# A change to a kernel

A Trainium2 kernel in raw Bass. Each change is traced through the code before it is run; then its result is given, and at the end why.

## The inputs

From the reference program:

~~~python
kernel_name = 'mk_decoder_postln_d4_seqx_r8_d4c26f'
~~~

The reference program's inputs, by name, type and shape:

~~~text
x: float32 [64, 64, 256]
ctx_2048: float32 [64, 64, 256]
mask_1xSxS2_ff0: float32 [1, 64, 64]
L0_attn_q_w: float32 [256, 256]
L0_attn_q_b: float32 [256]
L0_attn_k_w: float32 [16, 256]
L0_attn_k_b: float32 [16]
L0_attn_v_w: float32 [16, 256]
L0_attn_v_b: float32 [16]
L0_attn_o_w: float32 [256, 256]
L0_attn_o_b: float32 [256]
L0_ffn_wq_gate: int32 [704, 256]
L0_ffn_s_gate: float32 [704]
L0_ffn_wq_up: int32 [704, 256]
L0_ffn_s_up: float32 [704]
L0_ffn_wq_down: int32 [256, 704]
L0_ffn_s_down: float32 [256]
L1_attn_Wq: float32 [256, 2048]
L1_attn_bq: float32 [2048]
L1_attn_Wk: float32 [256, 128]
L1_attn_bk: float32 [128]
L1_attn_Wv: float32 [256, 128]
L1_attn_bv: float32 [128]
L1_attn_Wo: float32 [2048, 256]
L1_attn_bo: float32 [256]
L1_xattn_gamma: float32 []
L1_ffn_W_g: float32 [1024, 256]
L1_ffn_W_u: float32 [1024, 256]
L1_ffn_W_d: float32 [256, 1024]
L2_attn_w_qkv: float32 [768, 256]
L2_attn_w_swiglu: float32 [2048, 256]
L2_attn_w_out: float32 [256, 1024]
L2_xattn_w: float32 [256]
L2_xattn_u: float32 [256]
L2_ffn_weight: bfloat16 [256, 256]
L2_ffn_bias: bfloat16 [256]
L3_attn_Wq: float32 [256, 2048]
L3_attn_Wk: float32 [256, 2048]
L3_attn_Wv: float32 [256, 2048]
L3_attn_Wproj: float32 [2048, 256]
L3_attn_q_rms_w: float32 [128]
L3_attn_k_rms_w: float32 [128]
L3_attn_subln_w: float32 [128]
L3_xattn_Wq: float32 [256, 2048]
L3_xattn_bq: float32 [2048]
L3_xattn_Wk: float32 [256, 512]
L3_xattn_bk: float32 [512]
L3_xattn_Wv: float32 [256, 512]
L3_xattn_bv: float32 [512]
L3_xattn_Wo: float32 [2048, 256]
L3_xattn_qn_w: float32 [128]
L3_xattn_kn_w: float32 [128]
L3_ffn_w_fc: float32 [1024, 256]
L3_ffn_w_proj: float32 [256, 1024]
~~~

## The kernel

This version passes the check below. Parts that the changes do not touch are left out, as marked.

~~~python
import numpy as np
import concourse.bass as bass
from concourse import mybir
from contextlib import ExitStack
F32 = mybir.dt.float32
BF16 = mybir.dt.bfloat16
FP8 = mybir.dt.float8e4
I32 = mybir.dt.int32
ACT = mybir.ActivationFunctionType
ALU = mybir.AluOpType
AX = mybir.AxisListType
P = 128
D = 256
DH = D // P
SEQ = 64
# ... lines 16 to 19 left out
        self.sem, self.base, self.per = sem, base, per
    def at(self, t, k):
        assert t.index >= 0
        return self.base + self.per * t.index + k
    def all(self, t):
        return self.at(t, self.per)
# ... lines 26 to 28 left out
    def sem(self, t):
        return self.sems[t.index % len(self.sems)]
    def all(self, t):
        n = len(self.sems)
        return self.bases[t.index % n] + self.per * (t.index // n + 1)
class Once:
    def __init__(self, sem, base, n):
        self.sem, self.base, self.n = sem, base, n
    def at(self, k):
        return self.base + k
# ... lines 39 to 41 left out
class Tile:
    def __init__(self, index):
        self.index = index
    def __sub__(self, n):
        return Tile(self.index - n)
def begun(t):
    return t.index >= 0
def first(t):
    return t.index == 0
class Plan:
    def __init__(self, nc, ins, out, ctx):
        self.nc, self.ins, self.out, self.ctx = nc, ins, out, ctx
        self.NT = ins["x"].shape[0] * SEQ // P
# ... lines 55 to 57 left out
        self.slot = ""
# ... lines 59 to 65 left out
        at = self.totals[self.slot + name]
        self.totals[self.slot + name] += n
        return at
    def steps(self, name, per=1):
        return Steps(self._sem(name), self._claim(name, per * self.NT), per)
    def transfers(self, name, dmas, buffers=2):
        names = [f"{name}_{i}" for i in range(buffers)]
        sems = [self._sem(n) for n in names]
        bases = [self._claim(n, 16 * dmas * ((self.NT + buffers - 1 - i) // buffers)) for i, n in enumerate(names)]
        return Transfers(sems, bases, 16 * dmas)
    def once(self, name, n=1):
        return Once(self._sem(name), self._claim(name, n), n)
# ... lines 78 to 96 left out
    last = max(lag for together in phases for lag, _ in together)
# ... lines 98 to 113 left out
class Stage:
# ... lines 115 to 117 left out
        self.p, self.nc, self.NT = plan, plan.nc, plan.NT
# ... lines 119 to 139 left out
    def load(self, tensor, source):
        self.loads.append((tensor, source))
# ... lines 142 to 146 left out
    def wait_x(self, eng, t):
        if self.source_stage is not None:
            steps = self.source_stage.x_new
            eng.wait_ge(steps.sem, steps.all(t))
# ... lines 151 to 158 left out
    def head_act(self, act, t, s, bank, last_use):
# ... lines 160 to 162 left out
        self.nc.scalar.copy(self.xT[s][:], bank[:, 0:D].rearrange("p (h c) -> p h c", h=DH)).then_inc(self.xT_ready.sem, 1)
# ... lines 164 to 206 left out
        self.wait, self.steps, self.t, self.k = wait, steps, t, 0
# ... lines 208 to 213 left out
class CausalAttention(Stage):
    H, HD, G = 16, 16, 2
    def __init__(self, plan, weights, source):
# ... lines 217 to 238 left out
        self.mx = wk("max", [P, H])
# ... lines 240 to 245 left out
        B = p.bank
        self.bT, self.bA, self.bP, self.bO, self.bY = B[0], B[1], (B[4], B[5]), B[6], B[7]
        self.bS = p.ps[:, 2:4, :]
        st = p.steps
        self.projected = st("projected")
        self.q_ready = st("q_ready", 4)
        self.scored = st("scored")
        self.maxed = st("maxed", 2)
        self.exped = st("exped", 2)
# ... lines 255 to 262 left out
        self.zeroed = p.once("zeroed", 1)
    def setup_pool(self, pool):
        pool.memset(self.pr[:], 0.0).then_inc(self.zeroed.sem, 1)
# ... lines 266 to 268 left out
    def p0_pe(self, pe, t, s):
# ... lines 270 to 287 left out
        for _ in range(3):
            yield
        pe.wait_ge(self.q_ready.sem, self.q_ready.at(t, 3))
        if begun(t - 1):
            pe.wait_ge(self.maxed.sem, self.maxed.all(t - 1))
# ... lines 293 to 298 left out
        last.then_inc(self.scored.sem, 1)
# ... lines 300 to 302 left out
    def p0_dve(self, dve, t, s):
# ... lines 304 to 308 left out
        if begun(t - 1):
            dve.wait_ge(self.scored.sem, self.scored.all(t - 1))
# ... lines 311 to 319 left out
    def p1_dve(self, dve, t, s):
        v = self.nc.vector
        S = self.bS.rearrange("p g (h k) -> p (g h) k", k=SEQ)
        dve.wait_ge(self.scored.sem, self.scored.all(t))
        v.tensor_reduce(self.mx[:], S, AX.X, ALU.max).then_inc(self.maxed.sem, 1)
        dve.wait_ge(self.maxed.sem, self.maxed.at(t, 1))
        if begun(t - 1):
            dve.wait_ge(self.exped.sem, self.exped.all(t - 1))
        v.tensor_tensor(self.sc[:], S, self.mx[:].unsqueeze(2).to_broadcast([P, self.H, SEQ]), ALU.subtract).then_inc(self.maxed.sem, 1)
    def p1_act(self, act, t, s):
        for _ in range(4):
            yield
        if first(t):
            act.wait_ge(self.zeroed.sem, self.zeroed.done)
        act.wait_ge(self.maxed.sem, self.maxed.all(t))
        if begun(t - 1):
            act.wait_ge(self.p_turned.sem, self.p_turned.all(t - 1))
        for b in (0, 1):
            rows = slice(b * SEQ, (b + 1) * SEQ)
            self.nc.scalar.activation(self.pr[rows, :, b, :], self.sc[rows], ACT.Exp, scale=self.HD ** -0.5).then_inc(self.exped.sem, 1)
# ... lines 340 to 380 left out
    def p2_act(self, act, t, s):
        for c in range(4):
# ... lines 383 to 387 left out
            self.nc.scalar.copy(self.pT[c % 2][:], self.bP[c % 2].rearrange("p (h c) -> p h c", h=4)).then_inc(self.p_copied.sem, 1)
# ... lines 389 to 393 left out
        self.nc.scalar.copy(self.oT[:], self.bY[:, D:2 * D].rearrange("p (h c) -> p h c", h=DH)).then_inc(self.oT_ready.sem, 1)
# ... lines 395 to 420 left out
class ChannelAttention(Stage):
# ... lines 422 to 426 left out
        wk, p, st = self.work, plan, plan.steps
# ... lines 428 to 435 left out
        self.scored = st("scored")
        self.maxed = st("maxed", 2)
        self.exped = st("exped", 4)
        self.cn_ready = st("cn_ready", 2)
        self.zeroed = p.once("zeroed", 1)
        self.SCALE = D ** -0.5
    def setup_pool(self, pool):
        for n in range(self.LOADED):
            last = pool.memset(self.c[n][:], 0.0)
        last.then_inc(self.zeroed.sem, 1)
    def p0_sp(self, sp, t, s):
        if first(t):
            sp.wait_ge(self.zeroed.sem, self.zeroed.done)
        n = t.index % self.LOADED
        if begun(t - self.LOADED):
            sp.wait_ge(self.scored.sem, self.scored.all(t - self.LOADED))
# ... lines 452 to 456 left out
    def score_pe(self, pe, t, s):
# ... lines 458 to 465 left out
        last.then_inc(self.scored.sem, 1)
    def max_dve(self, dve, t, s):
        v = self.nc.vector
        dve.wait_ge(self.scored.sem, self.scored.all(t))
        if begun(t - 2):
            dve.wait_ge(self.exped.sem, self.exped.all(t - 2))
        v.tensor_reduce(self.nm[s][:], self.bS[s].rearrange("p b (e d) -> p (b e) d", e=DH), AX.X, ALU.max, negate=True).then_inc(self.maxed.sem, 1)
        dve.wait_ge(self.maxed.sem, self.maxed.at(t, 1))
        v.tensor_scalar(self.nms[s][:], self.nm[s][:], self.SCALE, None, ALU.mult).then_inc(self.maxed.sem, 1)
    def exp_act(self, act, t, s):
        act.wait_ge(self.maxed.sem, self.maxed.all(t))
# ... lines 477 to 516 left out
class IntegerFFN(Stage):
# ... lines 518 to 522 left out
        wk, st = self.work, plan.steps
# ... lines 524 to 536 left out
        self.made = st("made", self.CH); self.gated = st("gated", self.CH); self.hidden = st("hidden", self.CH)
        self.zeroed = p.once("zeroed", 3); self.dequantised = p.once("dequantised", 4)
    def setup_pool(self, pool):
        full, rest = self.HID // P, self.HID % P
        for k, w in enumerate((self.wg[:, :, self.HID:], self.wu[:, :, self.HID:], self.wd[rest:, full, :])):
            pool.memset(w, 0.0).then_inc(self.zeroed.sem, 1)
            pool.wait_ge(self.zeroed.sem, self.zeroed.at(k + 1))
    def setup_dve(self, dve):
# ... lines 545 to 555 left out
        v.scalar_tensor_tensor(w, w.bitcast(I32), -128.0, self.sd[0:rest, :], ALU.add, ALU.mult).then_inc(self.dequantised.sem, 1)
    def p0_pe(self, pe, t, s):
        self.head_pe(pe, t, s, self.bT)
        pe.wait_ge(self.xT_ready.sem, self.xT_ready.all(t))
        if first(t):
            pe.wait_ge(self.dequantised.sem, self.dequantised.done)
            pe.wait_ge(self.zeroed.sem, self.zeroed.done)
        for c in range(self.CH):
# ... lines 564 to 571 left out
            last.then_inc(self.made.sem, 1)
    def p0_act(self, act, t, s):
        self.head_act(act, t, s, self.bT, self.made)
    def p1_act(self, act, t, s):
        for c in range(self.CH):
            act.wait_ge(self.made.sem, self.made.at(t, c + 1))
# ... lines 578 to 604 left out
class SharedHeadAttention(Stage):
    HQ, HD = 16, 128
    VALUES = 6
    def __init__(self, plan, weights, source):
        super().__init__(plan, weights, source)
        p, wk, st = plan, self.work, plan.steps
# ... lines 611 to 623 left out
        two = lambda label, shape: [wk(f"{label}{s}", shape) for s in (0, 1)]
# ... lines 625 to 629 left out
        B = p.bank
        self.bT, self.bA, self.bS, self.bP, self.bO, self.bY = B[0], (B[1], B[2]), B[3], B[4], B[5], (B[6], B[7])
        self.projected = st("projected"); self.q_ready = st("q_ready", 2); self.v_ready = st("v_ready"); self.scored = st("scored")
        self.maxed = st("maxed"); self.exped = st("exped"); self.p_ready = st("o_ready", 2)
        self.p_turned = st("p_turned"); self.p_copied = st("p_copied"); self.weighed = st("weighed"); self.oT_ready = st("oT_ready")
        self.xb_ready = st("xb_ready")
        self.wo_ready = p.once("dequantised", 1)
    def setup_dve(self, dve):
        dve.wait_ge(self.loaded.sem, self.loaded.done)
        self.nc.vector.tensor_reduce(self.wo_sum[:], self.wo[:].rearrange("p h n -> p n h"), AX.X, ALU.add).then_inc(self.wo_ready.sem, 1)
# ... lines 640 to 646 left out
    def turn_act(self, act, t, s):
# ... lines 648 to 650 left out
        self.nc.scalar.copy(self.xT[s][:], self.bT[:, 0:D].rearrange("p (h c) -> p h c", h=DH)).then_inc(self.xT_ready.sem, 1)
# ... lines 652 to 665 left out
    def bias_dve(self, dve, t, s):
        v = self.nc.vector
        dve.wait_ge(self.projected.sem, self.projected.all(t))
        if begun(t - 2):
            dve.wait_ge(self.scored.sem, self.scored.all(t - 2))
        v.tensor_scalar(self.kT[s][:], self.bA[s][:, 0:P], self.bk[:, 0:1], 1.0 / self.HD, ALU.add, ALU.mult).then_inc(self.q_ready.sem, 1)
        v.tensor_scalar(self.vT[s][:], self.bA[s][:, P:2 * P], self.bv[:, 0:1], None, ALU.add).then_inc(self.q_ready.sem, 1)
    def values_act(self, act, t, s):
# ... lines 674 to 677 left out
        self.nc.scalar.copy(self.v[n][:], self.bA[s][:, 2 * P:3 * P]).then_inc(self.v_ready.sem, 1)
    def score_pe(self, pe, t, s):
# ... lines 680 to 684 left out
        nc.tensor.matmul(self.bS[:, 0:P], self.p.ident_bf[:], self.mask[:], start=False, stop=True).then_inc(self.scored.sem, 1)
    def max_dve(self, dve, t, s):
        dve.wait_ge(self.scored.sem, self.scored.all(t))
        if begun(t - 2):
            dve.wait_ge(self.exped.sem, self.exped.all(t - 2))
        self.nc.vector.tensor_reduce(self.nm[s][:], self.bS[:, 0:P], AX.X, ALU.max, negate=True).then_inc(self.maxed.sem, 1)
    def exp_act(self, act, t, s):
        act.wait_ge(self.maxed.sem, self.maxed.all(t))
        if begun(t - 2):
            act.wait_ge(self.p_ready.sem, self.p_ready.all(t - 2))
        self.nc.scalar.activation(self.e[s][:], self.bS[:, 0:P], ACT.Exp, bias=self.nm[s][:, 0:1],
# ... lines 696 to 711 left out
    def copy_probs_act(self, act, t, s):
# ... lines 713 to 715 left out
        self.nc.scalar.copy(self.pT[s][:], self.bP[:, 0:P]).then_inc(self.p_copied.sem, 1)
    def weigh_pe(self, pe, t, s):
# ... lines 718 to 721 left out
        self.nc.tensor.matmul(self.bO[:, 0:P], self.v[t.index % self.VALUES][:], self.pT[s][:], start=True, stop=True).then_inc(self.weighed.sem, 1)
    def out_act(self, act, t, s):
# ... lines 724 to 726 left out
        self.nc.scalar.activation(self.oT[s][:], self.bO[:, 0:P], ACT.Identity, bias=self.bv[:, 0:1]).then_inc(self.oT_ready.sem, 1)
# ... lines 728 to 743 left out
    def programs(self):
        return {
            "pe": [(6, self.out_pe), (5, self.weigh_pe), (4, self.turn_probs_pe), (2, self.score_pe), (1, self.project_pe), (0, self.turn_pe)],
            "act": [(5, self.out_act), (4, self.copy_probs_act), (2, self.values_act), (2, self.exp_act), (0, self.turn_act)],
            "dve": [(7, self.sum_dve), (3, self.normalise_dve), (2, self.max_dve), (1, self.bias_dve), (7, self.tail_scale)],
            "pool": [(7, self.tail_pool), (6, self.bias_x_pool)],
            "sp": [],
# ... lines 751 to 767 stand in the diff
        nc = self.nc
        self.scratch = [nc.dram_tensor(f"parts_{n}", [NT, 3, self.TOK, self.HEADS, D], BF16, kind="Internal").ap() for n in ("context", "x")]
        self.src = [wk(f"context{s}", [P, D]) for s in (0, 1)]
        self.parts = [[wk(f"parts{i}{s}", [P, 3, D], BF16) for s in (0, 1)] for i in (0, 1)]
        self.rest = [wk(f"rest{i}", [P, 2, D]) for i in (0, 1)]
        self.kq = [[wk(f"stack{i}{n}", [P, self.HEADS, D], BF16) for n in range(self.STACK_BUFFERS)] for i in (0, 1)]
        self.cT = [wk(f"contextT{s}", [P, DH, P]) for s in (0, 1)]
        self.va = [wk(f"values{s}", [P, DH, self.HEADS, 32]) for s in (0, 1)]
        self.mx = [wk(f"neg_max{s}", [P, DH, self.HEADS]) for s in (0, 1)]
        self.m1, self.m2 = wk("neg_max_rest1", [P, DH, self.HEADS]), wk("neg_max_rest2", [P, DH, self.HEADS])
        self.m3 = wk("neg_max_parts", [P, DH, 4, 32], BF16)
        self.mT = [wk(f"neg_maxT{s}", [P, D], BF16) for s in (0, 1)]
        self.e = [wk(f"exps{n}", [P, DH, D]) for n in range(8)]
# ... lines 781 to 804 stand in the diff
    def stack(self, i, t):
        return self.kq[i][t.index % self.STACK_BUFFERS]
    def source_sp(self, sp, t, s):
        if begun(t - 2):
            sp.wait_ge(self.split[0].sem, self.split[0].at(t - 2, 2))
        sp.dma_start(self.src[s][:], self.p.ctx_tiles[:, t.index, :]).then_inc(self.src_ready.sem(t), 16)
    def parts_sp(self, sp, t, s):
# ... lines 812 to 823 left out
    def split_parts(self, eng, i, t, s, x):
        link = Links(eng.wait_ge, self.split[i], t)
        part, rest = self.parts[i][s], self.rest[i]
        link(eng.tensor_copy(part[:, 0, :], x))
        link(eng.tensor_tensor(rest[:, 0, :], x, part[:, 0, :], ALU.subtract))
        link(eng.tensor_copy(part[:, 1, :], rest[:, 0, :]))
        link(eng.tensor_tensor(rest[:, 1, :], rest[:, 0, :], part[:, 1, :], ALU.subtract))
        link(eng.tensor_copy(part[:, 2, :], rest[:, 1, :]))
        link.close()
    def stack_sp(self, sp, t, s):
        if first(t):
            sp.wait_ge(self.zeroed.sem, self.zeroed.done)
        sp.wait_ge(self.parted.sem(t), self.parted.all(t))
        if begun(t - self.STACK_BUFFERS):
            sp.wait_ge(self.scored.sem, self.scored.all(t - self.STACK_BUFFERS))
        for i, stacks in enumerate(self.STACKS):
            source = self.scratch[i][t.index].rearrange("j d h c -> j d (h c)")
            for row, blocks, part, step in stacks:
                parts = source[part:part + blocks] if step or blocks == 1 else source[part:part + 1].to_broadcast([blocks, self.TOK, self.HEADS * D])
                rows = self.stack(i, t)[self.TOK * row:self.TOK * (row + blocks), :, :]
                sp.dma_start(rows.rearrange("p h c -> p (h c)"), parts).then_inc(self.stacked.sem(t), 16)
        if begun(t - 2):
            sp.wait_ge(self.v_ready.sem, self.v_ready.all(t - 2))
# ... lines 847 to 869 stand in the diff
        m3 = lambda j: self.m3[:, :, j, 0:self.HEADS]
        dve.wait_ge(self.maxed.sem, self.maxed.all(t))
        if begun(t - 1):
            dve.wait_ge(self.m_turned.sem, self.m_turned.all(t - 1))
        v.tensor_copy(m3(0), self.mx[s][:]).then_inc(self.m_split.sem, 1)
        yield
        dve.wait_ge(self.m_split.sem, self.m_split.at(t, 1))
        v.tensor_tensor(self.m1[:], self.mx[s][:], m3(0), ALU.subtract).then_inc(self.m_split.sem, 1)
        dve.wait_ge(self.m_split.sem, self.m_split.at(t, 2))
        v.tensor_copy(m3(1), self.m1[:]).then_inc(self.m_split.sem, 1)
        yield
        dve.wait_ge(self.m_split.sem, self.m_split.at(t, 3))
# ... lines 882 to 904 stand in the diff
            pool.wait_ge(self.weighed.sem, self.weighed.all(t - 2))
        va = self.va[s][:].rearrange("p l (g r) m -> p l g r m", r=4)
        cT = self.cT[s][:].rearrange("p l (g r d) -> p l g r d", r=4, d=self.TOK)
        for r in range(4):
            pool.tensor_copy(va[:, :, :, r, self.TOK * r:self.TOK * (r + 1)], cT[:, :, :, r, :]).then_inc(self.v_ready.sem, 1)
    @staticmethod
    def head_of(n):
        r, g = divmod(n, 4)
        return 4 * g + r
    def score(self, pe, t, s, n):
# ... lines 915 to 931 stand in the diff
        if r == 0:
            pe.wait_ge(self.v_ready.sem, self.v_ready.all(t))
            if begun(t - 2):
                pe.wait_ge(self.o_read.sem, self.o_read.all(t - 2))
        for part in range(4):
            l, ones = divmod(part, 2)
            for g in range(4):
                n = 4 * r + g
                left = self.ones[:, r, :] if ones else self.va[s][:, l, self.head_of(n), :]
                out = self.bO[s][32 * g:32 * g + 32, ones * D:(ones + 1) * D]
# ... lines 942 to 944 left out
    def score_pe(self, pe, t, s):
        for tick in range(self.STEP):
            if tick >= self.SCORES_FROM:
                self.score(pe, t, s, tick - self.SCORES_FROM)
            for r in range(4):
                if tick == self.SCORES_FROM + 4 * r + 5:
                    self.weigh(pe, t, s, r)
            yield
    def score_late_pe(self, pe, t, s):
        for tick in range(self.STEP):
            n = tick + self.STEP - self.SCORES_FROM
            if n < self.HEADS:
                self.score(pe, t, s, n)
            for r in range(4):
                if tick + self.STEP == self.SCORES_FROM + 4 * r + 5:
                    self.weigh(pe, t, s, r)
            yield
    def exp(self, act, t, n):
        act.wait_ge(self.scored.sem, self.scored.at(t, n + 1))
        if n % 4 == 0:
            if n >= 8:
# ... lines 966 to 972 stand in the diff
            if tick >= self.SCORES_FROM:
                self.exp(act, t, tick - self.SCORES_FROM)
            yield
    def exp_late_act(self, act, t, s):
        for tick in range(self.SCORES_FROM):
            self.exp(act, t, tick + self.STEP - self.SCORES_FROM)
            yield
    def out_dve(self, dve, t, s):
        v = self.nc.vector
        for _ in range(9):
            yield
        dve.wait_ge(self.weighed.sem, self.weighed.all(t))
        v.reciprocal(self.rd[:], self.bO[s][:, D:2 * D]).then_inc(self.o_read.sem, 1)
        yield
        dve.wait_ge(self.o_read.sem, self.o_read.at(t, 1))
        v.scalar_tensor_tensor(self.on[s][:], self.bO[s][:, 0:D], self.gamma[:, 0:1], self.rd[:], ALU.mult, ALU.mult).then_inc(self.o_read.sem, 1)
        yield
        dve.wait_ge(self.o_read.sem, self.o_read.all(t))
        v.tensor_tensor(self.r[s][:], self.on[s][:], self.p.x_all[:, t.index, :], ALU.add).then_inc(self.summed.sem, 1)
        yield
        dve.wait_ge(self.summed.sem, self.summed.at(t, 1))
        v.bn_stats(self.stats[s][:], self.r[s][:]).then_inc(self.summed.sem, 1)
        yield
        dve.wait_ge(self.summed.sem, self.summed.at(t, 2))
        v.bn_aggr(self.mv[s][:], self.stats[s][:]).then_inc(self.mv_ready.sem, 1)
        yield
        yield
        self.tail_scale(dve, t, s)
    def programs(self):
        return {
            "pe": [[(5, self.score_late_pe), (4, self.score_pe), (4, self.turn_max_pe), (3, self.max_pe)]],
# ... lines 1004 to 1010 stand in the diff
    HT = HID // P
    EPS = 1e-8
    def common(self):
        p, wk, st = self.p, self.work, self.p.steps
        self.n_stats = [wk(f"in_stats{s}", [P, 6]) for s in (0, 1)]
# ... lines 1016 to 1022 left out
        B = p.bank
        self.bT, self.bG, self.bU, self.bP, self.bY = B[0], (B[1], B[2]), (B[3], B[4]), (B[5], B[6]), B[7]
        self.n_summed = st("n_summed")
        self.n_mv_ready = st("n_mv_ready"); self.n_ve_ready = st("n_ve_ready"); self.n_rstd_ready = st("n_rstd_ready")
        self.made = st("made", 2); self.hidden = st("hidden", 2)
        self.h_turned = st("p_turned", 2); self.h_copied = st("p_copied", 2)
        self.eps_set = self.p.once("eps_set", 1)
# ... lines 1030 to 1052 left out
    def down_act(self, act, t, s):
        for c in (0, 1):
# ... lines 1055 to 1057 left out
            self.nc.scalar.copy(self.hT[:, 4 * c:4 * c + 4, :], self.bP[c].rearrange("p (j c) -> p j c", j=4)).then_inc(self.h_copied.sem, 1)
# ... lines 1059 to 1067 left out
class QuantisedFFN(NormedTernaryFFN):
    EPS, MAGIC = 1e-8, 1.5 * 2.0 ** 23
    def __init__(self, plan, weights, source):
        super().__init__(plan, weights, source)
        p, wk, st, H = plan, self.work, plan.steps, self.HID
# ... lines 1073 to 1091 left out
        self.ternary = p.once("dequantised", 6)
# ... lines 1093 to 1103 left out
    def p0_dve(self, dve, t, s):
# ... lines 1105 to 1108 left out
        link(v.tensor_reduce(self.amax[:], self.xn[:], AX.X, ALU.max, apply_absolute_value=True))
# ... lines 1110 to 1120 left out
    def p0_pe(self, pe, t, s):
        turned = self.bT.bitcast(BF16)
# ... lines 1123 to 1125 left out
        for h in range(DH):
            last = self.nc.tensor.transpose(turned[:, h * P:(h + 1) * P], self.xi[s][:, h * P:(h + 1) * P], self.p.ident_bf[:])
        last.then_inc(self.x_turned.sem, 1)
    def p0_act(self, act, t, s):
        act.wait_ge(self.x_turned.sem, self.x_turned.all(t))
        if begun(t - 2):
            act.wait_ge(self.made.sem, self.made.all(t - 2))
        self.nc.scalar.copy(self.xiT[s][:], self.bT.bitcast(BF16)[:, 0:D].rearrange("p (h c) -> p h c", h=DH)).then_inc(self.xT_ready.sem, 1)
    def p1_pe(self, pe, t, s):
# ... lines 1135 to 1137 left out
        for c in (0, 1):
# ... lines 1139 to 1143 left out
            last.then_inc(self.made.sem, 1)
    def p1_act(self, act, t, s):
        for c in (0, 1):
            act.wait_ge(self.made.sem, self.made.at(t, c + 1))
# ... lines 1148 to 1167 left out
class BitLinearFFN(NormedTernaryFFN):
# ... lines 1169 to 1171 left out
        p, wk, st, H = plan, self.work, plan.steps, self.HID
# ... lines 1173 to 1180 left out
        self.rows = wk("row_sums", [P, 2]); self.gam = wk("gamma", [P, 2]); self.thr = wk("threshold", [P, 2]); self.nthr = wk("neg_threshold", [P, 2])
# ... lines 1182 to 1221 left out
    def setup_pe(self, pe):
        pe.wait_ge(self.ternary.sem, self.ternary.at(2))
        pe.wait_ge(self.ones_set.sem, self.ones_set.done)
        self.nc.tensor.matmul(self.bT[:, 0:2], self.ones[:], self.rows[:], start=True, stop=True).then_inc(self.total.sem, 1)
# ... lines 1226 to 1254 left out
    def p1_pe(self, pe, t, s):
        pe.wait_ge(self.xT_ready.sem, self.xT_ready.all(t))
        for c in (0, 1):
# ... lines 1258 to 1261 left out
            last.then_inc(self.made.sem, 1)
    def p1_act(self, act, t, s):
        for c in (0, 1):
            act.wait_ge(self.made.sem, self.made.at(t, c + 1))
# ... lines 1266 to 1298 left out
class CumulativeAttention(Stage):
# ... lines 1300 to 1303 left out
    def __init__(self, plan, weights, source):
        super().__init__(plan, weights, source)
        p, wk, st = plan, self.work, plan.steps
# ... lines 1307 to 1330 left out
        B = p.bank
# ... lines 1332 to 1335 left out
        self.one, self.one_ready = wk("one", [P, 1]), p.once("zeroed", 1)
        self.projected = st("projected"); self.squared = st("squared", 3); self.scales = st("scales", 7)
        self.exped = st("exped", 2); self.weighted = st("weighted", 1); self.summed_up = st("scored")
        self.e1_ready = st("e1_ready"); self.y_steps = st("o_ready", 3); self.y_turned = st("o_turned"); self.yT_ready = st("oT_ready")
        self.made = st("made", self.CH); self.gated = st("gated", self.CH); self.hidden = st("hidden", 2 * self.CH)
# ... lines 1341 to 1378 left out
        wait = lambda sem, value: pool.wait_ge(sem, value)
# ... lines 1380 to 1393 left out
    def exp_act(self, act, t, s):
# ... lines 1395 to 1398 left out
        self.nc.scalar.activation(self.ww[:, 1, :], self.bQ[:, D:], ACT.Exp, scale=self.rr[s][:, 1:2]).then_inc(self.exped.sem, 1)
        self.nc.scalar.activation(self.eq[:], self.bQ[:, 0:D], ACT.Exp, scale=self.nrq[s][:, 0:1]).then_inc(self.exped.sem, 1)
# ... lines 1401 to 1429 left out
    def turn_y_act(self, act, t, s):
        act.wait_ge(self.y_turned.sem, self.y_turned.all(t))
        if begun(t - 2):
            act.wait_ge(self.made.sem, self.made.all(t - 2))
        self.nc.scalar.copy(self.yT[s][:], self.bZ[:, 0:D].rearrange("p (h c) -> p h c", h=DH)).then_inc(self.yT_ready.sem, 1)
    def gate_pe(self, c):
        def go(pe, t, s):
# ... lines 1437 to 1447 left out
            last.then_inc(self.made.sem, 1)
        return go
    def gate_act(self, c):
        def go(act, t, s):
            act.wait_ge(self.made.sem, self.made.at(t, c + 1))
# ... lines 1453 to 1488 left out
        four, two = range(4), range(2)
# ... lines 1490 to 1498 left out
class DecayedAttention(Stage):
# ... lines 1500 to 1504 left out
    def __init__(self, plan, weights, source):
        super().__init__(plan, weights, source)
        p, wk, st, R, T1 = plan, self.work, plan.steps, self.R, SEQ + 1
# ... lines 1508 to 1524 left out
        B = p.bank
# ... lines 1526 to 1530 left out
        self.zeroed = p.once("zeroed", 8); self.set_up = p.once("set_up", 4)
    def setup_pool(self, pool):
        fill = [(t[:], self.NEG) for t in (self.wseq, *self.kb)] + [(t[:], 0.0) for t in (self.a2, self.b2, self.ev2, self.pb, self.qb)]
        for t, value in fill:
            pool.memset(t, value).then_inc(self.zeroed.sem, 1)
    def setup_dve(self, dve):
        dve.wait_ge(self.loaded.sem, self.loaded.done)
        dve.wait_ge(self.zeroed.sem, self.zeroed.done)
# ... lines 1539 to 1556 left out
    def turn_x_act(self, act, t, s):
        if first(t):
            act.wait_ge(self.zeroed.sem, self.zeroed.done)
# ... lines 1560 to 1562 left out
        self.nc.scalar.copy(self.kb[s][:, :, 1:], self.bT[:, 0:D].rearrange("p (r t) -> p r t", r=self.R)).then_inc(self.xT_ready.sem, 1)
# ... lines 1564 to 1585 left out
    def exp_act(self, act, t, s):
# ... lines 1587 to 1591 left out
        for h in range(DH):
            at = slice(2 * h, 2 * h + 2)
            ac.activation(self.a2[:, at, 1:], self.d2[s][:, at, :], ACT.Exp, bias=self.w[:, h:h + 1]).then_inc(self.exped.sem, 1)
        ac.activation(self.b2[:, :, 1:], self.k2[s][:], ACT.Exp).then_inc(self.exped.sem, 1)
        ac.activation(self.ae[:], self.dd[s][:], ACT.Exp).then_inc(self.exped.sem, 1)
# ... lines 1597 to 1627 left out
    def turn_y_pe(self, pe, t, s):
# ... lines 1629 to 1631 left out
        pe.wait_ge(self.xT_ready.sem, self.xT_ready.all(Tile(min(t.index + 1, self.NT - 1))))
# ... lines 1633 to 1642 left out
        at = self.FIRST
# ... lines 1644 to 1651 left out
class Fp8Linear(Stage):
    EPS = 1e-6
    def __init__(self, plan, weights, source):
        super().__init__(plan, weights, source)
        p, wk, st = plan, self.work, plan.steps
# ... lines 1657 to 1661 left out
        self.scale, self.inv, self.both = wk("scales", [P, 2]), wk("inverse", [P, 2]), wk("product", [P, 1])
# ... lines 1663 to 1667 left out
        B = p.bank
        self.bT, self.bM, self.bY = B[0], B[1], B[7]
# ... lines 1670 to 1693 left out
    def setup_pe(self, pe):
        pe.wait_ge(self.maxes.sem, self.maxes.at(2))
        self.nc.tensor.transpose(self.bM[0:2, 0:P], self.m2[:], self.p.ident[:]).then_inc(self.m_turned.sem, 1)
        pe.wait_ge(self.maxes.sem, self.maxes.at(4))
        pe.wait_ge(self.ones_set.sem, self.ones_set.done)
        self.nc.tensor.matmul(self.bM[:, P:P + 2], self.ones[:], self.diag[:], start=True, stop=True).then_inc(self.m_turned.sem, 1)
# ... lines 1700 to 1710 left out
    def p0_act(self, act, t, s):
# ... lines 1712 to 1714 left out
        self.nc.scalar.copy(self.xq[s][:], self.x8[s][:].rearrange("p (h c) -> p h c", h=DH)).then_inc(self.xT_ready.sem, 1)
# ... lines 1716 to 1743 left out
class NormedHeadAttention(Stage):
# ... lines 1745 to 1750 left out
    def common(self, chunks, kv_heads, eps, norm_y):
        p, wk, st = self.p, self.work, self.p.steps
# ... lines 1753 to 1771 left out
        self.mx = wk("max", [P, self.H])
# ... lines 1773 to 1776 left out
        B = p.bank
        self.bA, self.bS, self.bP, self.bO = (B[0], B[1], B[3], B[4]), p.ps[:, 3:5, :], B[5], B[6]
        self.bR = self.bT = B[2]
        self.bY = self.bYT = B[7]
        self.made = st("made", self.U)
# ... lines 1782 to 1784 left out
        self.turned = st("q_turned", N); self.turned_out = st("q_ready", N)
        self.v_ready = st("v_ready", self.U - N)
        self.scored = st("scored")
        self.biased_scores = st("maxed", 3)
        self.exped = st("exped", 2); self.den_ready = st("den_ready")
# ... lines 1790 to 1793 left out
        self.zeroed = p.once("zeroed", 1)
    def setup_pool(self, pool):
        pool.memset(self.pr[:], 0.0).then_inc(self.zeroed.sem, 1)
# ... lines 1797 to 1806 left out
    def p0_pe(self, pe, t, s):
# ... lines 1808 to 1812 left out
        for tick in range(self.U + self.TURN):
            if tick < self.U:
# ... lines 1815 to 1819 left out
                last.then_inc(self.made.sem, 1)
            u = tick - self.TURN
            if u in self.normed_of:
# ... lines 1823 to 1828 left out
                last.then_inc(self.turned.sem, 1)
# ... lines 1830 to 1834 left out
        for h in range(self.H):
            for b in (0, 1):
                rows = slice(b * SEQ, (b + 1) * SEQ)
                last = nc.tensor.matmul(self.bS[rows, h // 8, (h % 8) * SEQ:(h % 8 + 1) * SEQ], self.qT[:, h, rows],
                                        self.kT[:, h // group, rows], start=True, stop=True)
        last.then_inc(self.scored.sem, 1)
    def turned_copy(self, act, t, s, u):
        kind, c = self.chunks[u]
        n = self.normed_of[u]
        act.wait_ge(self.turned.sem, self.turned.at(t, n + 1))
        if n == 0 and begun(t - 1):
            act.wait_ge(self.scored.sem, self.scored.all(t - 1))
# ... lines 1847 to 1853 left out
    def sum_squares(self, dve, t, n):
# ... lines 1855 to 1859 left out
        self.nc.vector.tensor_reduce(self.ss[n % 2][:], self.sq[:], AX.X, ALU.add).then_inc(self.ss_ready.sem, 1)
# ... lines 1861 to 1873 left out
    def scale_chunk(self, dve, t, n, x):
        dve.wait_ge(self.rr_ready.sem, self.rr_ready.at(t, n + 1))
        if n >= 2:
            dve.wait_ge(self.turned.sem, self.turned.at(t, n - 1))
        elif begun(t - 1):
            dve.wait_ge(self.turned.sem, self.turned.at(t - 1, self.N + n - 1))
# ... lines 1880 to 1893 left out
    def p1_act(self, act, t, s):
# ... lines 1895 to 1901 left out
        for b in (0, 1):
            rows = slice(b * SEQ, (b + 1) * SEQ)
# ... lines 1904 to 1985 left out
        p, wk, st = plan, self.work, plan.steps
# ... lines 1987 to 2083 left out
        wait = lambda sem, value: pool.wait_ge(sem, value)
# ... lines 2085 to 2110 left out
class ContextAttention(Stage):
# ... lines 2112 to 2116 left out
    def __init__(self, plan, weights, source):
        super().__init__(plan, weights, source)
        p, wk, st = plan, self.work, plan.steps
# ... lines 2120 to 2135 left out
        self.zeroed = p.once("zeroed", 1)
# ... lines 2137 to 2148 left out
        self.mx, self.den, self.rden = wk("max", [P, self.H]), wk("den", [P, self.H]), wk("rden", [P, self.H])
        self.pr, self.pT = wk("probs", [P, self.H, 2, SEQ]), wk("probsT", [P, self.UNIT, P])
        B = p.bank
        self.bA, self.bR, self.bS, self.bP, self.bW, self.bY = (B[0], B[1]), B[2], p.ps[:, 3:5, :], B[5], B[6], B[7]
        self.c_loaded = p.transfers("c_loaded", 1)
        self.made, self.emptied = st("made", 6), st("emptied", 6)
        self.squared, self.ss_ready = st("squared", self.N), st("ss_ready", self.N)
        self.ms_ready, self.rr_ready = st("ms_ready", self.N), st("rr_ready", self.N)
        self.normed, self.turned, self.turned_out = st("normed", self.N), st("q_turned", self.N), st("q_ready", self.N)
        self.scored, self.biased, self.exped = st("scored"), st("maxed", 3), st("exped")
# ... lines 2159 to 2288 left out
    def score_pe(self, pe, t, s):
# ... lines 2290 to 2293 left out
        for h in range(self.H):
            for b in (0, 1):
                rows = slice(b * SEQ, (b + 1) * SEQ)
# ... lines 2297 to 2322 left out
    def scale_probs_dve(self, dve, t, s):
# ... lines 2324 to 2329 left out
        for b in (0, 1):
            rows = slice(b * SEQ, (b + 1) * SEQ)
# ... lines 2332 to 2407 left out
def decoder(nc, ins, out):
    with ExitStack() as ctx:
        plan = Plan(nc, ins, out, ctx)
        NT = plan.NT
# ... lines 2412 to 2419 left out
        plan.ps = ctx.enter_context(nc.psum_tensor("banks", [P, 8, 512], F32))
# ... lines 2421 to 2432 left out
        for k, (weave, kinds, _) in enumerate(SECTIONS):
# ... lines 2434 to 2458 left out
        def load(sp, k):
            for stage in sections[k]:
                stage.issue_loads(sp)
        block = ctx.enter_context(nc.Block())
        @block.sync
        def _(sp):
# ... lines 2465 to 2484 left out
        def _(pool):
# ... lines 2486 to 2493 left out
        def _(act):
# ... lines 2495 to 2500 left out
        def _(dve):
# ... lines 2502 to 2507 left out
        def _(pe):
# ... lines 2509 to 2513 left out
def kernel(**inputs):
# ... lines 2515 to 2521 left out
    def rows(v, n=128):
# ... lines 2523 to 2571 left out
    host["c_select"] = np.tile(((i[:, None] % 32 == np.arange(16)[None]) & (i[:, None] < 96))[:, :, None], (1, 1, 128)).astype(bf16)
    host["c_den_columns"] = np.tile((np.arange(32)[None] // 8 == np.arange(4)[:, None])[None], (128, 1, 1)).astype(np.float32)
    nc = bacc.Bacc("TRN2", target_bir_lowering=False, num_devices=1)
    arrays, ins = {}, {}
# ... lines 2576 to 2578 left out
        ins[name] = nc.dram_tensor("in_" + name, v.shape, mybir.dt.from_np(v.dtype), kind="ExternalInput").ap()
# ... lines 2580 to 2583 left out
~~~

## The check

Each version is built for the chip and then run in the instruction-level simulator with its race detector on. The run must end, and the outputs must be finite and agree with the reference within bounds. A version can fail by a data race, a semaphore race, a deadlock, NaN or inf, wrong values, a read of memory that it has not written, or a refusal by the build. The simulator fills memory that was never written with NaN and refuses most reads of bytes that still belong to an earlier tile.

## Change 1, to the kernel above

~~~diff
--- before.py
+++ after.py
@@ -751,17 +751,18 @@
         }
 class PositionAttention(Stage):
     TOK, HEADS, Q = 8, 16, 256
-    STEP, SCORES_FROM = 16, 6
+    STEP, SCORES_FROM, TURN_AT = 16, 10, 4
     STACK_BUFFERS = 4
     STACKS = (((0, 3, 0, 0), (3, 2, 1, 0), (5, 1, 2, 0)),
               ((0, 3, 0, 1), (3, 2, 0, 1), (5, 1, 0, 0)))
+    ROWS, MAX_ROWS = 48, 64
+    TURN_SLOT = STEP - SCORES_FROM + TURN_AT
     unused = ("x_turned", "xT_ready", "y_ready")
     def __init__(self, plan, weights, source):
         super().__init__(plan, weights, source)
         p, wk, st = plan, self.work, plan.steps
         w = lambda label, shape, dt=F32: p.take(self.W, label, shape, dt)
         self.gamma = w("gamma", [P, 1]); self.load(self.gamma[:], p.ins["L1_xattn_gamma"])
-        self.sel = w("select", [P, self.HEADS, P], BF16); self.load(self.sel[:], p.ins["c_select"])
         self.ones = w("ones", [P, 4, 32]); self.load(self.ones[:], p.ins["c_den_columns"])
         self.finish_loads()
         NT = self.NT
@@ -781,24 +782,31 @@
         self.rd = wk("rden", [P, D])
         self.on = [wk(f"o{s}", [P, D]) for s in (0, 1)]
         B = p.bank
-        self.bM, self.bN, self.bE, self.bO = (B[0], B[1]), B[2], (B[3], B[4]), (B[5], B[6])
+        self.bM, self.bE, self.bO = (p.ps[:, 0:2, :], p.ps[:, 2:4, :]), (B[4], B[5]), (B[6], B[7])
         self.src_ready = p.transfers("src_ready", 1)
         self.split = [st("split_c", 5), st("split_x", 5)]
         self.parted = p.transfers("parted", 6)
         self.stacked = p.transfers("stacked", 6, self.STACK_BUFFERS)
         self.cT_ready = p.transfers("c_loaded", 1)
         self.v_ready = st("v_ready", 4)
-        self.made = st("made", 16)
-        self.maxed = st("maxed", 16)
+        self.made = st("made", 8)
+        self.maxed = st("maxed", 8)
         self.m_split = st("m_split", 5)
         self.m_turned = st("m_turned"); self.m_copied = st("m_copied")
         self.scored = st("scored", 16); self.exped = st("exped", 16); self.weighed = st("weighed", 4)
         self.o_read = st("o_ready", 2)
-        self.zeroed = p.once("zeroed", 1)
+        self.m_moved = p.transfers("m_moved", 3)
+        self.zeroed = p.once("zeroed", 3)
     def setup_pool(self, pool):
         for i in (0, 1):
             for n in range(self.STACK_BUFFERS):
-                pool.memset(self.kq[i][n][:].bitcast(I32), 0)
+                last = pool.memset(self.kq[i][n][:].bitcast(I32), 0)
+        last.then_inc(self.zeroed.sem, 1)
+        pool.wait_ge(self.zeroed.sem, self.zeroed.at(1))
+        for n in range(self.STACK_BUFFERS):
+            last = pool.memset(self.kq[0][n][32:self.MAX_ROWS], 1.0)
+        last.then_inc(self.zeroed.sem, 1)
+        pool.wait_ge(self.zeroed.sem, self.zeroed.at(2))
         for s in (0, 1):
             pool.memset(self.va[s][:], 0.0)
         pool.memset(self.m3[:].bitcast(I32), 0).then_inc(self.zeroed.sem, 1)
@@ -847,23 +855,29 @@
         sp.dma_start(self.cT[s][:], self.p.ctxT_tiles[:, t.index, :, :]).then_inc(self.cT_ready.sem(t), 16)
     def max_pe(self, pe, t, s):
         k, q = self.stack(0, t), self.stack(1, t)
+        rows = slice(0, self.ROWS)
         pe.wait_ge(self.stacked.sem(t), self.stacked.all(t))
         for g in range(self.HEADS):
-            if g >= 2:
-                pe.wait_ge(self.maxed.sem, self.maxed.at(t, g - 1))
-            elif begun(t - 1):
-                pe.wait_ge(self.maxed.sem, self.maxed.at(t - 1, 16 + g - 1))
+            i = g // 2
+            if g % 2 == 0:
+                if i >= 2:
+                    pe.wait_ge(self.maxed.sem, self.maxed.at(t, i - 1))
+                elif begun(t - 1):
+                    pe.wait_ge(self.maxed.sem, self.maxed.at(t - 1, 8 + i - 1))
             for h in range(DH):
-                last = self.nc.tensor.matmul(self.bM[g % 2][:, h * D:(h + 1) * D], q[:, g, h * P:(h + 1) * P], k[:, g, :], start=True, stop=True)
-            last.then_inc(self.made.sem, 1)
+                last = self.nc.tensor.matmul(self.bM[i % 2][:, g % 2, h * D:(h + 1) * D], q[rows, g, h * P:(h + 1) * P], k[rows, g, :], start=True, stop=True)
+            if g % 2 == 1:
+                last.then_inc(self.made.sem, 1)
             yield
     def max_dve(self, dve, t, s):
         v = self.nc.vector
-        for g in range(self.HEADS):
-            dve.wait_ge(self.made.sem, self.made.at(t, g + 1))
-            if g == 0 and begun(t - 2):
+        for i in range(8):
+            yield
+            dve.wait_ge(self.made.sem, self.made.at(t, i + 1))
+            if i == 0 and begun(t - 2):
                 dve.wait_ge(self.m_split.sem, self.m_split.at(t - 2, 2))
-            v.tensor_reduce(self.mx[s][:, :, g:g + 1], self.bM[g % 2].rearrange("p (h c) -> p h c", h=DH), AX.X, ALU.max, negate=True).then_inc(self.maxed.sem, 1)
+            v.tensor_reduce(self.mx[s][:, :, 2 * i:2 * i + 2].rearrange("p h g -> p g h"), self.bM[i % 2].rearrange("p g (h c) -> p g h c", h=DH),
+                            AX.X, ALU.max, negate=True).then_inc(self.maxed.sem, 1)
             yield
     def split_max_dve(self, dve, t, s):
         v = self.nc.vector
@@ -882,23 +896,39 @@
         v.tensor_tensor(self.m2[:], self.m1[:], m3(1), ALU.subtract).then_inc(self.m_split.sem, 1)
         dve.wait_ge(self.m_split.sem, self.m_split.at(t, 4))
         v.tensor_copy(m3(2), self.m2[:]).then_inc(self.m_split.sem, 1)
+    def slot(self, t, n):
+        return (self.HEADS + 1) * t.index + n + (1 if n >= self.TURN_SLOT else 0)
+    def turn_slot(self, t):
+        return (self.HEADS + 1) * (t.index - 1) + self.TURN_SLOT
+    def slot_free(self, eng, slot):
+        t, n = divmod(slot - 2, self.HEADS + 1)
+        if slot < 2 or (n == self.TURN_SLOT and t + 1 >= self.NT):
+            return
+        if n == self.TURN_SLOT:
+            eng.wait_ge(self.m_copied.sem, self.m_copied.all(Tile(t + 1)))
+        else:
+            eng.wait_ge(self.exped.sem, self.exped.at(Tile(t), n + 1 - (1 if n > self.TURN_SLOT else 0)))
     def turn_max_pe(self, pe, t, s):
-        for _ in range(4):
+        for _ in range(self.TURN_AT):
             yield
         pe.wait_ge(self.m_split.sem, self.m_split.all(t))
-        if begun(t - 1):
-            pe.wait_ge(self.m_copied.sem, self.m_copied.all(t - 1))
-        turned = self.bN[:].bitcast(BF16)
+        self.slot_free(pe, self.turn_slot(t))
+        turned = self.bE[self.turn_slot(t) % 2].bitcast(BF16)
         for h in range(DH):
             last = self.nc.tensor.transpose(turned[:, h * P:(h + 1) * P], self.m3[:, h].rearrange("p j h -> p (j h)"), self.p.ident_bf[:])
         last.then_inc(self.m_turned.sem, 1)
     def copy_max_act(self, act, t, s):
-        for _ in range(4):
+        for _ in range(self.TURN_AT):
             yield
         act.wait_ge(self.m_turned.sem, self.m_turned.all(t))
         if begun(t - 2):
-            act.wait_ge(self.scored.sem, self.scored.all(t - 2))
-        self.nc.scalar.copy(self.mT[s][:], self.bN[:].bitcast(BF16)[:, 0:D]).then_inc(self.m_copied.sem, 1)
+            act.wait_ge(self.m_moved.sem(t - 2), self.m_moved.all(t - 2))
+        self.nc.scalar.copy(self.mT[s][:], self.bE[self.turn_slot(t) % 2].bitcast(BF16)[:, 0:D]).then_inc(self.m_copied.sem, 1)
+    def move_max_sp(self, sp, t, s):
+        sp.wait_ge(self.m_copied.sem, self.m_copied.all(t))
+        for j in range(3):
+            sp.dma_start(self.stack(1, t)[self.ROWS + j:self.ROWS + j + 1, :, :],
+                         self.mT[s][32 * j:32 * j + self.HEADS, :]).then_inc(self.m_moved.sem(t), 16)
     def values_pool(self, pool, t, s):
         pool.wait_ge(self.cT_ready.sem(t), self.cT_ready.all(t))
         if begun(t - 2):
@@ -915,17 +945,13 @@
         k, q = self.stack(0, t), self.stack(1, t)
         h = self.head_of(n)
         if n == 0:
-            pe.wait_ge(self.m_copied.sem, self.m_copied.all(t))
+            pe.wait_ge(self.m_moved.sem(t), self.m_moved.all(t))
             if first(t):
                 pe.wait_ge(self.loaded.sem, self.loaded.done)
-        if n >= 2:
-            pe.wait_ge(self.exped.sem, self.exped.at(t, n - 1))
-        elif begun(t - 1):
-            pe.wait_ge(self.exped.sem, self.exped.at(t - 1, 16 + n - 1))
+        self.slot_free(pe, self.slot(t, n))
+        rows = slice(0, self.MAX_ROWS)
         for l in range(DH):
-            out = self.bE[n % 2][:, l * D:(l + 1) * D]
-            self.nc.tensor.matmul(out, k[:, h, l * P:(l + 1) * P], q[:, h, :], start=True, stop=False)
-            last = self.nc.tensor.matmul(out, self.sel[:, h, :], self.mT[s][:], start=False, stop=True)
+            last = self.nc.tensor.matmul(self.bE[self.slot(t, n) % 2][:, l * D:(l + 1) * D], k[rows, h, l * P:(l + 1) * P], q[rows, h, :], start=True, stop=True)
         last.then_inc(self.scored.sem, 1)
     def weigh(self, pe, t, s, r):
         pe.wait_ge(self.exped.sem, self.exped.at(t, 4 * r + 4))
@@ -966,7 +992,7 @@
                 act.wait_ge(self.weighed.sem, self.weighed.at(t, n // 4 - 1))
             elif begun(t - 1):
                 act.wait_ge(self.weighed.sem, self.weighed.at(t - 1, 4 + n // 4 - 1))
-        self.nc.scalar.activation(self.e[n % 8][:], self.bE[n % 2].rearrange("p (l c) -> p l c", l=DH), ACT.Exp,
+        self.nc.scalar.activation(self.e[n % 8][:], self.bE[self.slot(t, n) % 2].rearrange("p (l c) -> p l c", l=DH), ACT.Exp,
                                   scale=self.TOK ** -0.5).then_inc(self.exped.sem, 1)
     def exp_act(self, act, t, s):
         for tick in range(self.STEP):
@@ -1004,7 +1030,7 @@
             "act": [[(5, self.exp_late_act), (4, self.exp_act), (4, self.copy_max_act)]],
             "dve": [[(4, self.split_max_dve), (5, self.out_dve), (3, self.max_dve)]],
             "pool": [(3, self.values_pool), (5, self.tail_pool), (1, self.split_pool)],
-            "sp": [(2, self.stack_sp), (1, self.parts_sp), (0, self.source_sp)],
+            "sp": [(4, self.move_max_sp), (2, self.stack_sp), (1, self.parts_sp), (0, self.source_sp)],
         }
 class NormedTernaryFFN(Stage):
     HID = 1024
~~~

### Trace

1. Hunks in order.
 - Constants: `SCORES_FROM` 6 to 10, new `TURN_AT` 4, `ROWS` 48, `MAX_ROWS` 64, `TURN_SLOT` = 16-10+4 = 10. The `sel` tile and its load go.
 - Banks: `bM` becomes two pairs (0-1, 2-3), `bE` banks 4 and 5, `bO` 6 and 7, and `bN` goes. `made` and `maxed` drop to 8 per tile, `m_moved` is new (3 DMAs, two buffers), `zeroed` is 3.
 - `setup_pool`: ones into rows 32-63 of the four `kq[0]` buffers.
 - `max_pe`/`max_dve`: two heads per reduce, 48 contraction rows.
 - New `slot`, `turn_slot`, `slot_free`. The turn uses `bE`, and `copy_max_act` waits on `m_moved`.
 - New `move_max_sp`: `mT` to rows 48-50 of the q stack.
 - `score`: one matmul per half over 64 rows. `exp` reads by slot. The `sp` list gains lag 4.

2. Setup. The first increment sits on the last zero memset, and `pool.wait_ge(... at(1))` precedes the ones. Rows 32-63 start on a quadrant and keep the same Pool cores as the zeros beneath. Increments: 1 after zeros, 2 after ones, 3 on `m3`, so `done` is base+3. SP waits for it in `stack_sp` at t=0, before any stack DMA.

3. Do ones remain where data belongs? `STACKS` rows are blocks 0-2, 3-4 and 5, times 8, so DMAs fill rows 0-47 in every tile. Rows 48-63 of k stay 1.0. In q, rows 51-63 stay zero and rows 48-50 come from the move. The product over 64 rows is q·k plus the three max parts, which is what `sel` times `mT` added. `max_pe` stops at row 48, so a maximum left from t-4 is not counted.

4. Move operands. `m3[:, h]` flattened as (j h) puts part j of head g on partition 32j+g. The source `self.mT[s][32 * j:32 * j + self.HEADS, :]` is [16, 256] and the destination [1, 16, 256], 4096 elements each. Inside the destination the later dims stay in one partition row, so the partition rule holds. Could the differing ranks be refused? `stack_sp` already pairs [blocks, 8, 4096] with [8·blocks, 4096] in the printed passing code. Head g lands at stack head g, matching `q[rows, h, :]`.

5. Ordering of `mT` and q rows. ACT copy(t) waits `m_moved.all(t - 2)` before overwriting `mT[s]`; SP waits `m_copied.all(t)`; PE at n=0 waits `m_moved.all(t)`. Rows 48-50 were last read by scores of t-4, and `stack_sp(t)`, earlier on SP, waited `scored.all(t - 4)`. Each `m_moved` semaphore sees t only after t-2 completed, because copy(t) waited on it. Its full value of 48 per tile cannot be met by mixed increments.

6. Max pairs. PE i=0, 1 of t wait the 7th and 8th reduces of t-1; i=2 waits count 1, and i=7 waits 6, so pair i-2 is read. `made` rises on g odd, and matmuls complete in order. DVE reads [P, 2, 2, 256] over two banks and writes [P, 2, 2] into columns 2i, 2i+1 as (g, h): the axes match. `CausalAttention` also reduces over two banks. Each output is 256 fp32 within one bank.

7. Slot arithmetic. Scores 0-9 take 17t+0..9, the turn of t+1 takes 17t+10, and scores 10-15 take 17t+11..16.
 - Slot 17 checks 15: n=15 > 10, so `exped` 15, which is score 14. Slot 18 checks 16: `exped` 16. Slot 19 checks 17: `exped` 1 of tile 1.
 - Slot 12 checks 10 and waits `m_copied` of t+1. Slot 13 checks 11: `exped` 11, score 10.
 - The turn at slot 10 checks 8: `exped` 9.
 Every reader of the bank two slots back is covered.

8. First tile: turn slot is -7, bank index 1, no wait. Slot 1 also returns without a wait on that bank; is the copy still reading it? Score n=0 precedes it on PE and waits `m_moved`(0), which follows `m_copied`(0). Ordered.

9. Last tile: slot 12 returns since t+1 >= NT, and its bank was last read by exp 8. Score 10, just before on PE, waited `exped` 10, which includes exp 8.

10. If the weave follows list order, tick 4 issues score 10 (slot 11) before the turn (slot 10). Could that block? They use different banks and wait for `exped` 10 and 9, both from ACT ticks 2-3. ACT then does exp 10 and the copy, and score 11 waits on that copy. No cycle. The weaver itself is left out.

11. Late schedule. Scores 0-5 run at ticks 10-15, 6-15 at late ticks 0-9; `exp_late_act` covers ten. Weigh r=0 falls at tick 15, and r=1, 2, 3 at late ticks 3, 7, 11. Exp 8 needs weighed 1, exp 12 needs 2, exp 0 of the next tile needs 3 and exp 4 needs 4: each is issued earlier on PE.

12. Does `out_dve` block `max_dve`? At tick 9 DVE waits `weighed.all`, met at PE tick 11. By then DVE has done pairs 0-3 (ticks 1, 3, 5, 7). PE g=8 needs 3 and g=10 needs 4, so PE reaches the weigh, which precedes g=11 in the list. Afterwards g=12 needs 5 and g=14 needs 6, issued at ticks 9 and 11.

13. SP: the move waits on the turn of its own step, which needs `split_max_dve` early in that step. PE's `max_pe` that step needs `stacked` from the previous step. The new wait closes no loop visible here; `parts_sp` is left out.

14. Build. SBUF shrinks by 16·128·2 = 4096 bytes. Two semaphores are added; the total in use cannot be formed from the printed lines. K=48 and K=64 start at partition 0; the Trainium skill states no rule against them. Transposes write unit-step even runs of bf16, read back in the same form.

15. Forecast: a pass. The riskiest access is the shared `bE` bank for the turn, closed by `eng.wait_ge(self.m_copied.sem, self.m_copied.all(Tile(t + 1)))` and by the `m_moved` wait at n=0. Residual doubt lies in the semaphore count and the unseen weaver.

Verdict before the run: it passes the check (chance of passing: 83 in 100).

### Result

The version passed the check.

## Why change 1 passed

A near version failed with a data race:

~~~text
RaceCondition: Serialization hazard (Pool instruction with Q7 core 0 writing SBUF partitions 32-47 then Pool instruction with Q7 core 2 writing SBUF partitions 32-47): the earlier instruction is Pool instruction #350 and engine Pool is only synchronized with Pool instructions through #346 when the current instruction issues; two Q7 cores both reading, or both writing, the same 16 SBUF partitions at the same time can corrupt data and hang the Pool engine (seen on trn2 hardware). Make the Pool engine wait for the earlier instruction's completion before it issues the current one.
Earlier instruction:
[cut]
~~~

From that version to this one:

~~~diff
--- before.py
+++ after.py
@@ -797,5 +797,5 @@
         self.o_read = st("o_ready", 2)
         self.m_moved = p.transfers("m_moved", 3)
-        self.zeroed = p.once("zeroed", 2)
+        self.zeroed = p.once("zeroed", 3)
     def setup_pool(self, pool):
         for i in (0, 1):
@@ -805,5 +805,7 @@
         pool.wait_ge(self.zeroed.sem, self.zeroed.at(1))
         for n in range(self.STACK_BUFFERS):
-            pool.memset(self.kq[0][n][32:self.MAX_ROWS], 1.0)
+            last = pool.memset(self.kq[0][n][32:self.MAX_ROWS], 1.0)
+        last.then_inc(self.zeroed.sem, 1)
+        pool.wait_ge(self.zeroed.sem, self.zeroed.at(2))
         for s in (0, 1):
             pool.memset(self.va[s][:], 0.0)
~~~

The easiest place to break was `setup_pool`. The new fill `self.kq[0][n][32:self.MAX_ROWS]` starts at partition 32. In a Pool compute instruction the Q7 cores are counted from the operand's start partition, so core 0 writes partitions 32-47 and core 1 writes 48-63. A fill starting at partition 0, such as the zero fills or `self.va[s][:]`, uses cores 2 and 3 there.

The message states the rule: two cores that both write the same 16 SBUF partitions need a wait between them. It names partitions, not bytes, so the tensors need not overlap. The Trainium skill adds that consecutive Pool instructions are no barrier between cores.

The near version already waited for `at(1)`, between zeros and ones. It lacked the increment after the ones and `pool.wait_ge(self.zeroed.sem, self.zeroed.at(2))`. Its message has core 0, then core 2, on partitions 32-47, with the earlier instruction #350 and Pool synchronized through #346. The two ids differ by four and `STACK_BUFFERS` is 4, so the pair is likely the last ones fill and the first `va` fill. The new wait orders them, and `p.once("zeroed", 3)` makes room for its increment. The fills that follow in this `setup_pool`, of `va` and `m3`, start at partition 0 again.

The trace in hindsight. The forecast was right, but the trace missed the risk that the near version met. One claim of step 2 is false: that rows 32-63 "keep the same Pool cores as the zeros beneath". The ones fill uses cores 0 and 1 there, the zeros cores 2 and 3. Step 2 counted the increments 1, 2, 3 correctly but did not say what the `at(2)` wait orders, so step 15 named another access as riskiest.

The slot, bank, schedule and `maxed` counts in steps 6 to 12 recount correctly. Step 10 assumed the weave follows list order and step 12 relies on it too; step 13 left `parts_sp` open. The pass settles for the build and simulator the doubts over semaphore count, weaver and DMA ranks; none of it was run on a chip.

To carry over. When a change adds a Pool fill that starts at a nonzero partition, count the Q7 cores from that start. Check for a completion wait both before and after it against Pool instructions starting elsewhere that write the same 16 partitions, even in other tensors.
